# A change to a kernel

A Trainium2 kernel in raw Bass. Each change is traced through the code before it is run; then its result is given, and at the end why.

## The inputs

The reference program's inputs, by name, type and shape:

~~~text
L0_attn_x: float32 [2, 2048, 256]
L0_attn_Wq: float32 [256, 256]
L0_attn_Wk: float32 [256, 256]
L0_attn_Wv: float32 [256, 256]
L0_attn_Wg: float32 [256, 256]
L0_attn_Wo: float32 [256, 256]
L0_attn_Wb: float32 [256, 16]
L0_attn_Wa: float32 [256, 16]
L0_attn_dt_bias: float32 [16]
L0_attn_A_log: float32 [16]
L0_attn_norm_w: float32 [16]
L0_ffn_w_gate: int32 [768, 256]
L0_ffn_w_up: int32 [768, 256]
L0_ffn_w_down: int32 [256, 768]
L1_attn_Lambda_real: float32 [128]
L1_attn_Lambda_imag: float32 [128]
L1_attn_C_real: float32 [256, 128]
L1_attn_C_imag: float32 [256, 128]
L1_attn_param_D: float32 [256]
L1_attn_gamma: float32 [256]
L1_attn_beta: float32 [256]
L1_ffn_weights: float32 [256, 256]
L1_ffn_scale: float32 [256]
L1_ffn_bias: float32 [256]
~~~

## The kernel

This version passes the check below. Parts that the changes do not touch are left out, as marked.

~~~python
from contextlib import ExitStack
import concourse.bass as bass
from concourse import mybir
F32 = mybir.dt.float32
F32R = mybir.dt.float32r
I32 = mybir.dt.int32
ALU = mybir.AluOpType
ACT = mybir.ActivationFunctionType
AX_X = mybir.AxisListType.X
P = 128
DM = 256
KD = DM // P
HID = 768
MH = HID // P
NH, HD = 16, 16
G2 = NH * HD // P
BLK = 4
NT = 32
TB = 16
NBLK = NT // BLK
NG = NT * NH
CPG = 16
NLOAD = DM // CPG
TWO_PI_A = 6.28125
TWO_PI_B = 6.283185307179586 - 6.28125
N_CONST = 5 * P + 3 * 32 + 2 + 4 + 4
RSQRT_GUESS = 1597463007.0
ROUND = 12582912.0
# ... lines 29 to 32 left out
        self.eng, self.sem, self.n = eng, sem, 0
    def seq(self, ins):
        ins.then_inc(self.sem, 1)
        self.n += 1
        self.eng.wait_ge(self.sem, self.n)
# ... lines 38 to 43 left out
def rows_of(ap):
    return ap.rearrange("(k p) n -> p k n", p=P)
def all_rows(ap, n):
    return bass.AP(tensor=ap.tensor, offset=0, ap=[[0, P], [1, n]])
def rsqrt_start(v, own, val, y, t, src, times, eps):
    own.seq(v.tensor_scalar(val, src, times, eps, ALU.mult, ALU.add))
    own.seq(v.tensor_scalar(t.bitcast(I32), val.bitcast(I32), 1, None, ALU.logical_shift_right))
def rsqrt_dve(v, own, dst, val, y, t):
    for to in (y, y, dst):
        own.seq(v.tensor_tensor(t, y, y, ALU.mult))
        own.seq(v.scalar_tensor_tensor(out=t, in0=t, scalar=-0.5, in1=val, op0=ALU.mult, op1=ALU.mult))
        own.seq(v.scalar_tensor_tensor(out=to, in0=t, scalar=1.5, in1=y, op0=ALU.add, op1=ALU.mult))
def rsqrt_pool(g, own, dst, val, y, t):
    for to in (y, y, dst):
        own.seq(g.tensor_tensor(t, y, y, ALU.mult))
        own.seq(g.tensor_tensor(t, t, val, ALU.mult))
        own.seq(g.tensor_scalar(t, t, -0.5, 1.5, ALU.mult, ALU.add))
# ... lines 61 to 64 left out
def build(nc, io):
    ctx = ExitStack()
    with ctx:
        def sem(name):
            return ctx.enter_context(nc.semaphore(name))
        def sb(name, cols, dt=F32):
            return ctx.enter_context(nc.sbuf_tensor(name, [P, cols], dt))
        B = Box()
        B.io = io
        B.nc = nc
        B.psum = ctx.enter_context(nc.psum_tensor("psum", [P, 4096], F32))[:]
        B.bank = [B.psum[:, 512 * i:512 * i + 512] for i in range(8)]
        B.X_sb = sb("X", NT * DM)
        B.X = B.X_sb[:].rearrange("p (t d) -> p t d", t=NT)
        B.stats = sb("ln_stats", 6 * BLK)
        B.mean_var = sb("ln_mean_var", 2 * NT)
        B.MV = B.mean_var[:].rearrange("p (t two) -> p t two", two=2)
        B.rstd = sb("ln_rstd", NT)
        B.newton = sb("newton", 3 * NT)
        B.consts = sb("consts", N_CONST)
        c = B.consts
        B.ident, B.upto, B.after, B.head_diag, B.flip = (c[:, i * P:(i + 1) * P] for i in range(5))
        B.seen, B.unseen = c[:, 5 * P:5 * P + 32], c[:, 5 * P + 32:5 * P + 64]
        B.parity, B.block_rows = c[:, 5 * P + 64:5 * P + 66], c[:, 5 * P + 66:5 * P + 70]
        B.pair_diag, B.minus_rows = c[:, 5 * P + 70:5 * P + 102], c[:, 5 * P + 102:5 * P + 106]
        B.ident_sb, B.unseen_sb = sb("ident_r", P), sb("unseen_r", 32)
        B.ident_r, B.unseen_r = B.ident_sb[:].bitcast(F32R), B.unseen_sb[:].bitcast(F32R)
        B.w_gate = sb("w_gate", KD * HID)
        B.w_up = sb("w_up", KD * HID)
        B.w_down = sb("w_down", MH * DM)
        B.w_bin = sb("w_bin", KD * DM)
        B.pow_re = sb("pow_re", P + 1)
        B.pow_im = sb("pow_im", P + 1)
        B.neg_pow_im = sb("neg_pow_im", P + 1)
        B.into_re = sb("into_re", P)
        B.into_im = sb("into_im", P)
        B.C_re = sb("C_re", DM)
        B.C_im = sb("C_im", DM)
        B.step_im_neg = sb("step_im_neg", 1)
        B.taps_dram = nc.dram_tensor("taps_scratch", (DM, 2 * P), F32, kind="Internal")
        B.P_dram = nc.dram_tensor("within_scratch", (NT, 65536), F32, kind="Internal")
        B.T_dram = nc.dram_tensor("inverse_scratch", (NT, 65536), F32, kind="Internal")
        S = Box()
        S.phase = sem("phase_end")
        S.dve, S.pool, S.act = sem("dve_own"), sem("pool_own"), sem("act_own")
# ... lines 110 to 115 stand in the diff
        block = ctx.enter_context(nc.Block())
        plan = (("start", 0), ("ffn", 0), ("gates", 0), ("delta", 0), ("ffn", 1), ("binary", 0), ("space", 0), ("binary", 1))
        made = {}
        def phase_memory(kind, shape, within=None):
            mem = ExitStack()
            def take(name, cols):
                return mem.enter_context(nc.sbuf_tensor(f"{kind}_{name}", [P, cols], F32))[:]
# ... lines 123 to 130 left out
        both = phase_memory("both", shared_memory)
# ... lines 132 to 138 left out
        B.X2, B.MV2, B.rows = made["late"].X2, made["late"].MV2, made["late"].rows
        B.bias_parts, B.thirty_second = made["late"].bias_parts, made["late"].thirty_second
# ... lines 141 to 146 left out
        def tensor(eng):
            steps = {"start": start_tensor, "ffn": ffn_tensor, "gates": gates_tensor, "delta": delta_tensor, "binary": binary_tensor,
                     "space": space_tensor}
            for n, (kind, run) in enumerate(plan):
                steps[kind](eng, B, made[kind], S, run)
                phase_end(eng, n)
        def scalar(eng):
# ... lines 154 to 156 left out
            for n, (kind, run) in enumerate(plan):
                steps[kind](eng, own, B, made[kind], S, run)
                phase_end(eng, n)
        def vector(eng):
# ... lines 161 to 163 left out
            for n, (kind, run) in enumerate(plan):
                steps[kind](eng, own, B, made[kind], S, run)
                phase_end(eng, n)
        def gpsimd(eng):
# ... lines 168 to 170 left out
            for n, (kind, run) in enumerate(plan):
                steps[kind](eng, own, B, made[kind], S, run)
                phase_end(eng, n)
        def sync(eng):
            steps = {"start": start_sync, "gates": gates_sync, "delta": delta_sync, "binary": binary_sync, "space": space_sync}
            for n, (kind, run) in enumerate(plan):
# ... lines 177 to 183 left out
        block.gpsimd(gpsimd)
        block.sync(sync)
def start_sems(S, sem):
# ... lines 187 to 202 stand in the diff
    for b in range(NBLK):
# ... lines 204 to 310 stand in the diff
    own.seq(v.bn_aggr(MV[:, t, :], s))
def norm_factors(v, own, B, MV):
    val, y, t = (B.newton[:, k * NT:(k + 1) * NT] for k in range(3))
    rsqrt_start(v, own, val, y, t, MV[:, :, 1], 1.0, 1e-5)
    own.seq(v.tensor_scalar(y.bitcast(I32), t.bitcast(I32), -1.0, RSQRT_GUESS, ALU.mult, ALU.add))
    rsqrt_dve(v, own, B.rstd[:], val, y, t)
def normalize(v, B, dst, X, MV, t):
    return v.tensor_scalar(dst, X[:, t, :], MV[:, t, 0:1], B.rstd[:, t:t + 1], ALU.subtract, ALU.mult)
def ffn_sems(S, sem):
    S.xn, S.xt_ps, S.xt_hi, S.xt_lo = sem("f_xn"), sem("f_xt_ps"), sem("f_xt_hi"), sem("f_xt_lo")
    S.gate_mm, S.up_mm, S.silu = sem("f_gate_mm"), sem("f_up_mm"), sem("f_silu")
    S.hid, S.hid_hi, S.hid_lo = sem("f_hid"), sem("f_hid_hi"), sem("f_hid_lo")
    S.out_mm, S.x_new = sem("f_out_mm"), sem("f_x_new")
def ffn_memory(M, take):
    M.xn = take("xn", BLK * DM)
    M.XT = [[[take(f"XT{s}{hl}{k}", 512) for k in range(KD)] for hl in range(2)] for s in range(2)]
    M.H = [[take(f"H{s}{hl}", MH * 512) for hl in range(2)] for s in range(2)]
    M.silu = [take(f"silu{i}", 512) for i in range(3)]
    M.hid = [take(f"hid{i}", 512) for i in range(3)]
def turn_block(pe, B, S, xn, b, count):
    n = count + b
    pe.wait_ge(S.xn, n + 1)
    for k in range(KD):
        if n > 0:
            pe.wait_ge(S.xt_lo, 2 * (n - 1) + k + 1)
        for j in range(BLK):
            i = pe.transpose(B.bank[4 + k][:, j * P:(j + 1) * P], xn[:, j * DM + k * P:j * DM + (k + 1) * P], B.ident)
        i.then_inc(S.xt_ps, 1)
def ffn_order(gate_up, prep, down):
    prep(0)
    for b in range(NBLK):
        for m in range(MH):
# ... lines 343 to 348 left out
def ffn_tensor(pe, B, M, S, run):
    blocks = 0 if run == 0 else NBLK
    base, tiles = MH * blocks, BLK * blocks
    def prep(b):
        turn_block(pe, B, S, M.xn, b, blocks)
    def gate_up(b, m):
        n = MH * b + m
# ... lines 356 to 359 left out
        for w, bank, done in ((B.w_gate, B.bank[n % 2], S.gate_mm), (B.w_up, B.bank[2 + n % 2], S.up_mm)):
            if w is B.w_up and n >= 2:
                pe.wait_ge(S.hid, base + n - 1)
            for k in range(KD):
# ... lines 364 to 367 left out
    def down(b):
        pe.wait_ge(S.hid_lo, base + MH * b + MH)
        for j in range(BLK):
# ... lines 371 to 374 left out
            for m in range(MH):
                for hl in range(2):
                    i = pe.matmul(o, M.H[b % 2][hl][:, m * 512 + j * P:m * 512 + (j + 1) * P].bitcast(F32R),
                                  B.w_down[:, m * DM:(m + 1) * DM].bitcast(F32R), start=(m == 0 and hl == 0),
                                  stop=(m == MH - 1 and hl == 1))
            i.then_inc(S.out_mm, 1)
    ffn_order(gate_up, prep, down)
def ffn_scalar(a, own, B, M, S, run):
    blocks = 0 if run == 0 else NBLK
    base = MH * blocks
    def prep(b):
        for k in range(KD):
            a.wait_ge(S.xt_ps, 2 * (blocks + b) + k + 1)
            if b >= 2:
                a.wait_ge(S.up_mm, base + MH * (b - 1))
            a.activation(M.XT[b % 2][0][k].bitcast(F32R), B.bank[4 + k][:], ACT.Copy).then_inc(S.xt_hi, 1)
    def gate_up(b, m):
        n = MH * b + m
# ... lines 393 to 395 left out
        a.activation(M.silu[n % 3], B.bank[n % 2][:], ACT.Silu, scale=1.0 / 127.0).then_inc(S.silu, 1)
# ... lines 397 to 399 left out
def ffn_vector(v, own, B, M, S, run):
    blocks = 0 if run == 0 else NBLK
    base, tiles = MH * blocks, BLK * blocks
    norm_factors(v, own, B, B.MV)
    def prep(b):
# ... lines 405 to 410 left out
        for k in range(KD):
            v.wait_ge(S.xt_hi, 2 * n + k + 1)
            v.tensor_tensor(M.XT[b % 2][1][k].bitcast(F32R), B.bank[4 + k][:], M.XT[b % 2][0][k], ALU.subtract).then_inc(S.xt_lo, 1)
# ... lines 414 to 424 left out
    def down(b):
        for j in range(BLK):
            t = BLK * b + j
            v.wait_ge(S.out_mm, tiles + t + 1)
            v.scalar_tensor_tensor(out=B.X[:, t, :], in0=B.bank[6 + t % 2][:, 0:DM], scalar=0.5 / (127.0 * 127.0),
                                   in1=B.X[:, t, :], op0=ALU.mult, op1=ALU.add).then_inc(S.x_new, 1)
# ... lines 431 to 433 left out
def ffn_gpsimd(g, own, B, M, S, run):
# ... lines 435 to 438 left out
    def gate_up(b, m):
# ... lines 440 to 442 left out
        g.tensor_tensor(lo.bitcast(F32R), M.hid[n % 3], hi, ALU.subtract).then_inc(S.hid_lo, 1)
# ... lines 444 to 447 left out
    S.b_xn, S.b_xt_ps, S.b_xt, S.b_mm = sem("b_xn"), sem("b_xt_ps"), sem("b_xt"), sem("b_mm")
    S.b_clip, S.b_x, S.b_weights, S.rows_in = sem("b_clip"), sem("b_x"), sem("b_weights"), sem("rows_in")
    S.moved = [sem(f"moved{b}") for b in range(NBLK)]
def late_memory(M, take):
    M.X2 = take("X", NT * DM).rearrange("p (t d) -> p t d", t=NT)
    M.MV2 = take("mean_var", 2 * NT).rearrange("p (t two) -> p t two", two=2)
    M.rows = [take(f"{n}_row", DM) for n in ("scale", "bias", "gamma", "beta")]
    M.bias_parts, M.thirty_second = take("bias_parts", DM), take("thirty_second", P)
def binary_memory(M, take):
    M.xn = [take(f"xn{i}", BLK * DM) for i in range(2)]
    M.XT = [[take(f"XT{s}{k}", 512) for k in range(KD)] for s in range(3)]
    M.Y = [take(f"Y{i}", 2 * DM) for i in range(4)]
def binary_tensor(pe, B, M, S, run):
    blocks, pairs = run * NBLK, run * NT // 2
    def turn(b):
        pe.wait_ge(S.b_xn, blocks + b + 1)
        for k in range(KD):
            if blocks + b > 0:
                pe.wait_ge(S.b_xt, 2 * (blocks + b - 1) + k + 1)
            for j in range(BLK):
                i = pe.transpose(B.bank[4 + k][:, j * P:(j + 1) * P], M.xn[b % 2][:, j * DM + k * P:j * DM + (k + 1) * P], B.ident)
            i.then_inc(S.b_xt_ps, 1)
    def project(b):
        pe.wait_ge(S.b_xt, 2 * (blocks + b) + 2)
        pe.wait_ge(S.b_weights, 1)
        for h in range(2):
# ... lines 474 to 480 left out
            for j in range(2):
                for k in range(KD):
                    i = pe.matmul(o[:, j * DM:(j + 1) * DM], M.XT[b % 3][k][:, (2 * h + j) * P:(2 * h + j + 1) * P],
                                  B.w_bin[:, k * DM:(k + 1) * DM], start=False, stop=(k == KD - 1), skip_group_check=True)
# ... lines 485 to 491 left out
def binary_scalar(a, own, B, M, S, run):
    blocks, pairs = run * NBLK, run * NT // 2
    for b in range(NBLK):
        for k in range(KD):
# ... lines 496 to 498 left out
            a.activation(M.XT[b % 3][k], B.bank[4 + k][:], ACT.Copy).then_inc(S.b_xt, 1)
def binary_vector(v, own, B, M, S, run):
    blocks, pairs = run * NBLK, run * NT // 2
# ... lines 502 to 508 left out
    def weights():
        scale_row, bias_row = B.rows[0], B.rows[1]
        parts = B.bias_parts.bitcast(F32R)
        v.tensor_scalar(B.thirty_second[0:64, :].bitcast(F32R), B.ident[0:64, :], 0.0, 1.0 / 32, ALU.mult, ALU.add)
        v.wait_ge(S.rows_in, 64)
        for k in range(KD):
            w = B.w_bin[:, k * DM:(k + 1) * DM]
# ... lines 516 to 518 left out
        v.tensor_tensor(parts[32:64, :], bias_row[32:64, :], B.bias_parts[32:64, :], ALU.subtract).then_inc(S.b_weights, 1)
# ... lines 520 to 543 left out
def binary_gpsimd(g, own, B, M, S, run):
    pairs = run * NT // 2
    X = B.X if run == 0 else B.X2
    for p in range(NT // 2):
        g.wait_ge(S.b_clip, pairs + p + 1)
        x = X[:, 2 * p:2 * p + 2, :]
        g.tensor_tensor(x, M.Y[p % 4].rearrange("p (j n) -> p j n", j=2), x, ALU.add).then_inc(S.b_x, 1)
def binary_sync(e, B, M, S, run):
    pairs = run * NT // 2
    if run == 0:
        for r, name in zip(B.rows, ("scale", "bias", "gamma", "beta")):
            e.dma_start(r, all_rows(B.io[name], DM)).then_inc(S.rows_in, 16)
# ... lines 556 to 561 left out
                    e.dma_start(B.X2[to:to + 32, t:t + 2, :], src).then_inc(S.moved[b], 16)
        return
    out = B.io["out"].rearrange("(t p) d -> p t d", p=P)
# ... lines 565 to 570 stand in the diff
    S.w_in, S.wo_in, S.vec_in = sem("d_w_in"), sem("d_wo_in"), sem("d_vec_in")
    S.a_xn, S.a_xt_ps, S.a_xt, S.a_logit = sem("a_xn"), sem("a_xt_ps"), sem("a_xt"), sem("a_logit")
    S.a_expb, S.a_neg, S.a_exp1, S.a_plus = sem("a_expb"), sem("a_neg"), sem("a_exp1"), sem("a_plus")
    S.a_ln, S.a_decay, S.a_cum, S.a_sum = sem("a_ln"), sem("a_decay"), sem("a_cum"), sem("a_sum")
    S.a_sums, S.a_last = sem("a_sums"), sem("a_last")
def shared_memory(M, take):
    M.w_in = take("w_in", KD * (QKVG + 2 * NH)).rearrange("p (k n) -> p k n", k=KD)
    M.w_out = take("w_out", KD * DM)
    M.beta, M.adec, M.eg, M.ekd = (take(n, NG) for n in ("beta", "adec", "eg", "ekd"))
    M.egl = take("egl", NT * 8)
def gates_memory(M, take):
    M.vec = take("vec", 2 * NH + 1)
    M.dt_row, M.A_row, M.nw_col = M.vec[:, 0:NH], M.vec[:, NH:2 * NH], M.vec[:, 2 * NH:]
    M.hexp = take("hexp", G2 * P)
# ... lines 585 to 590 stand in the diff
        e.dma_start(M.w_in[:, :, o:o + c], rows_of(io[name])).then_inc(S.w_in, 16)
    e.dma_start(M.dt_row, all_rows(io["dt_bias"], NH)).then_inc(S.vec_in, 16)
# ... lines 593 to 599 stand in the diff
    for b in range(NBLK):
        pe.wait_ge(S.a_xn, b + 1)
        for k in range(KD):
            if b > 0:
                pe.wait_ge(S.a_xt, 2 * (b - 1) + k + 1)
            for j in range(BLK):
                i = pe.transpose(bank[k][:, j * P:(j + 1) * P], M.xn[:, j * DM + k * P:j * DM + (k + 1) * P], B.ident)
            i.then_inc(S.a_xt_ps, 1)
        pe.wait_ge(S.a_xt, 2 * b + 2)
        for j in range(BLK):
            t = BLK * b + j
            o = bank[4 + t // 16][:, (t % 16) * 32:(t % 16) * 32 + 32]
# ... lines 612 to 617 stand in the diff
    for t in range(NT):
        i = pe.matmul(bank[2][0:NH, 4 * t:4 * t + 4], M.adec[:, t * NH:(t + 1) * NH], B.block_rows, start=True, stop=True)
    i.then_inc(S.a_sum, 1)
# ... lines 621 to 625 left out
def gates_scalar(a, own, B, M, S, run):
    bank = B.bank
    for b in range(NBLK):
        if b > 0:
            a.wait_ge(S.a_logit, b)
# ... lines 631 to 636 stand in the diff
        src = bank[4 + hf][:].rearrange("p (t n) -> p t n", n=32)
        a.activation(dst, src[:, :, 0:NH], ACT.Exp, scale=-1.0).then_inc(S.a_expb, 1)
    a.wait_ge(S.vec_in, 64)
    a.activation(M.A_row, M.A_row, ACT.Exp)
    a.wait_ge(S.a_neg, 1)
    a.activation(M.wk[2], M.wk[2], ACT.Exp, scale=-1.0).then_inc(S.a_exp1, 1)
# ... lines 643 to 645 left out
    a.activation(M.eg, bank[0][:], ACT.Exp)
    a.wait_ge(S.a_cum, 2)
    a.activation(M.ekd, bank[1][:], ACT.Exp)
    a.wait_ge(S.a_sum, 1)
    a.activation(M.sums[0:NH, :], bank[2][0:NH, 0:P], ACT.Copy).then_inc(S.a_sums, 1)
    a.wait_ge(S.a_last, 1)
    a.activation(M.egl.rearrange("p (n g) -> p g n", g=G2), bank[3][:, 0:2 * P].rearrange("p (g n) -> p g n", g=G2), ACT.Exp)
def gates_vector(v, own, B, M, S, run):
    bank, seq = B.bank, own.seq
    norm_factors(v, own, B, B.MV)
    for b in range(NBLK):
        if b > 0:
            v.wait_ge(S.a_xt_ps, 2 * b)
# ... lines 659 to 664 stand in the diff
        dst = w1[:, hf * 256:hf * 256 + 256].rearrange("p (t n) -> p t n", n=NH)
        src = bank[4 + hf][:].rearrange("p (t n) -> p t n", n=32)
        v.wait_ge(S.a_expb, hf + 1)
        seq(v.tensor_tensor(dst, src[:, :, NH:], bcast_mid(M.dt_row, 16), ALU.add))
    seq(v.tensor_scalar(w2, w1, -1.0, None, ALU.mult))
    v.tensor_tensor(w2, w1, w2, ALU.max).then_inc(S.a_neg, 1)
    seq(v.tensor_scalar(w0, w0, 1.0, None, ALU.add))
    v.reciprocal(M.beta, w0)
# ... lines 673 to 675 left out
    v.tensor_scalar(w2, w2, 1.0, None, ALU.add).then_inc(S.a_plus, 1)
    v.wait_ge(S.a_ln, 1)
    seq(v.scalar_tensor_tensor(out=w2, in0=w1, scalar=0.0, in1=w2, op0=ALU.max, op1=ALU.add))
# ... lines 679 to 684 stand in the diff
SLOTS = NT + LAG_OUT + 1
HALF_SOLVE = 30
def delta_sems(S, sem):
    S.p_xn, S.p_xt_ps, S.p_xt, S.p_qk, S.p_vg = sem("p_xn"), sem("p_xt_ps"), sem("p_xt"), sem("p_qk"), sem("p_vg")
    S.p_sq, S.p_guess, S.p_rs, S.p_qn, S.p_kn = sem("p_sq"), sem("p_guess"), sem("p_rs"), sem("p_qn"), sem("p_kn")
    S.p_v, S.p_tanh, S.p_gate = sem("p_v"), sem("p_tanh"), sem("p_gate")
    S.p_kb, S.p_kg, S.p_kd, S.p_qg = sem("p_kb"), sem("p_kg"), sem("p_kd"), sem("p_qg")
    S.f_du, S.f_d, S.f_e, S.f_kq_ps, S.f_kb_ps = sem("f_du"), sem("f_d"), sem("f_e"), sem("f_kq_ps"), sem("f_kb_ps")
    S.f_mv, S.f_kbt, S.f_qgt, S.f_kk, S.f_pt, S.f_at = (sem(n) for n in "f_mv f_kbt f_qgt f_kk f_pt f_at".split())
    S.i_out, S.i_in = [sem("i_out0"), sem("i_out1")], [sem("i_in0"), sem("i_in1")]
    S.i_step, S.i_back = sem("i_step"), [sem("i_back0"), sem("i_back1")]
    S.i_diag = [sem("i_diag0"), sem("i_diag1")]
    S.u_pad, S.u_mm, S.u_ut, S.u_wt = sem("u_pad"), sem("u_mm"), sem("u_ut"), sem("u_wt")
    S.s_ws, S.s_y, S.s_b, S.s_bm, S.s_x = sem("s_ws"), sem("s_y"), sem("s_b"), sem("s_bm"), sem("s_x")
    S.s_wide0, S.s_wide1 = sem("s_wide0"), sem("s_wide1")
    S.s_e0, S.s_1, S.s_e1, S.s_o, S.zero = sem("s_e0"), sem("s_1"), sem("s_e1"), sem("s_o"), sem("zero")
    S.o_sq, S.o_sb, S.o_guess, S.o_rs, S.o_mul, S.o_gate = (sem(n) for n in "o_sq o_sb o_guess o_rs o_mul o_gate".split())
    S.o_t_ps, S.o_t, S.o_w, S.o_x = sem("o_t_ps"), sem("o_t"), sem("o_w"), sem("o_x")
def delta_memory(M, take):
    def some(name, n, cols):
        return [take(f"{name}{i}", cols) for i in range(n)]
    M.xn_t, M.xT_t, M.sq = take("xn_t", DM), take("xT_t", DM), take("sq", 512)
    M.ssq, M.rs, M.rs_work = take("ssq", 32), take("rs", 32), take("rs_work", 96)
    M.Kn, M.Qn, M.Kb, M.Qg = (take(n, DM) for n in ("Kn", "Qn", "Kb", "Qg"))
    M.VK, M.Kd, M.gate = some("VK", 6, 512), some("Kd", 7, DM), some("gate", 8, DM)
    M.DU, M.E, M.KbT, M.MV = take("DU", 512), take("E", 512), take("KbT", DM), take("MV", 1024)
    M.QgT, M.AT, M.PT = some("QgT", 6, DM), some("AT", 6, 512), take("PT", 512)
    M.PR, M.tmp = some("PR", 2, 1024), take("tmp", 256)
    M.T = some("T", 2, NH * P)
    M.pad, M.UT, M.WT = take("pad", 4 * DM), take("UT", DM), some("WT", 4, DM)
    M.S0, M.X1, M.S1, M.E0, M.E1, M.Bm = some("S0", 2, P), take("X1", P), take("S1", P), take("E0", P), take("E1", P), take("Bm", P)
    M.wide = some("wide", 2, 512)
    M.yq = [[take(f"y{i}_block{q}", DM) for q in range(4)] for i in range(2)]
    M.o_sb, M.o_sq, M.oT = take("o_sb", DM), take("o_sq", DM), take("oT", DM)
    M.o_ss, M.o_rs, M.o_work = take("o_ss", NH), take("o_rs", NH), take("o_work", 3 * NH)
# ... lines 720 to 727 left out
def at(stage, t, *more):
    if 0 <= t < NT:
        stage(t, *more)
def delta_sync(e, B, M, S, run):
# ... lines 732 to 757 left out
    for n in range(SLOTS):
        at(within_out, n - LAG_FORM)
        if n % 2 == 0:
            if 0 <= (n - 2) // 2 < NT // 2:
                pair_in((n - 2) // 2)
            if 0 <= (n - 4) // 2 < NT // 2:
                pair_back((n - 4) // 2)
def delta_tensor(pe, B, M, S, run):
    bank = B.bank
    def turn_x(t):
# ... lines 768 to 772 left out
        for k in range(KD):
            i = pe.transpose(bank[7][:, DM + k * P:DM + (k + 1) * P], M.xn_t[:, k * P:(k + 1) * P], B.ident)
# ... lines 775 to 831 left out
    def apply(t):
# ... lines 833 to 838 left out
        else:
            pe.wait_ge(S.f_at, NT)
# ... lines 841 to 946 left out
def delta_scalar(a, own, B, M, S, run):
    bank = B.bank
    def keep_xt(t):
# ... lines 950 to 954 left out
        a.activation(M.xT_t, bank[7][:, DM:], ACT.Copy).then_inc(S.p_xt, 1)
# ... lines 956 to 960 left out
    def keep_v(t):
# ... lines 962 to 964 left out
        a.activation(of_heads(M.VK[t % 6], 0), heads(bank[5][:, 0:DM]), ACT.Copy).then_inc(S.p_v, 1)
    def tanh_g(t):
# ... lines 967 to 969 left out
        a.activation(M.gate[t % 8], bank[5][:, DM:], ACT.Tanh, scale=0.5).then_inc(S.p_tanh, 1)
    def exp_decays(t):
# ... lines 972 to 974 left out
        a.activation(M.E, bank[0][:], ACT.Exp).then_inc(S.f_e, 1)
# ... lines 976 to 984 left out
    def keep_kb(t):
# ... lines 986 to 988 left out
        a.activation(M.KbT, bank[2][:, 0:DM], ACT.Copy).then_inc(S.f_kbt, 1)
    def keep_qg(t):
# ... lines 991 to 993 left out
        a.activation(M.QgT[t % 6], bank[2][:, DM:], ACT.Copy).then_inc(S.f_qgt, 1)
# ... lines 995 to 1007 left out
    def keep_ut(t):
# ... lines 1009 to 1011 left out
        a.activation(M.UT, bank[3][:, 0:DM], ACT.Copy).then_inc(S.u_ut, 1)
# ... lines 1013 to 1044 left out
    def keep_o(t):
# ... lines 1046 to 1051 left out
        a.activation(M.o_sb, bank[5][:, 0:DM], ACT.Copy).then_inc(S.o_sb, 1)
    def keep_ot(t):
# ... lines 1054 to 1056 left out
        a.activation(M.oT, bank[7][:, 0:DM], ACT.Copy).then_inc(S.o_t, 1)
# ... lines 1058 to 1076 left out
def delta_vector(v, own, B, M, S, run):
    bank, seq = B.bank, own.seq
# ... lines 1079 to 1087 left out
    def guess_qk(t):
        val, y, tmp = (M.rs_work[:, k * 32:(k + 1) * 32] for k in range(3))
        rsqrt_start(v, own, val, y, tmp, M.ssq, 1.0, 1e-6)
        v.tensor_scalar(y.bitcast(I32), tmp.bitcast(I32), -1.0, RSQRT_GUESS, ALU.mult, ALU.add).then_inc(S.p_guess, 1)
    def keep_gate(t):
# ... lines 1093 to 1095 left out
        v.scalar_tensor_tensor(out=gate, in0=gate, scalar=1.0, in1=bank[5][:, DM:], op0=ALU.add, op1=ALU.mult).then_inc(S.p_gate, 1)
# ... lines 1097 to 1127 left out
    def solve(n, first, end):
# ... lines 1129 to 1131 left out
        R = M.PR[m % 2]
        R3 = R.rearrange("p (c i) -> p c i", i=SUB)
        for k in range(first, end):
            k += 0 if n % 2 else HALF_SOLVE
            if k == 0:
                v.wait_ge(S.i_in[m % 2], 16 * (m // 2 + 1))
                v.memset(R[:, 0:1024:SUB + 1], 1.0).then_inc(S.i_step, 1)
# ... lines 1139 to 1153 left out
        both = B.psum[:, 3072:4096].rearrange("p (s n) -> p s n", s=2)[:, :, 0:2 * SUB].rearrange("p s (g c) -> p s g c", g=G2)
        v.tensor_tensor(M.Bm.rearrange("p (s g c) -> p s g c", s=2, g=G2), both,
                        B.pair_diag.unsqueeze(1).unsqueeze(1).to_broadcast([P, 2, G2, SUB]), ALU.mult).then_inc(S.s_bm, 1)
    def new_state(t, half):
        v.wait_ge(S.s_bm, 2 * t + half + 1)
        if half == 0:
            v.wait_ge(S.s_e0, t + 1)
            v.tensor_tensor(M.X1, M.E0, M.Bm, ALU.subtract).then_inc(S.s_x, 1)
        else:
# ... lines 1163 to 1165 left out
            v.tensor_tensor(M.S0[(t + 1) % 2], M.E1, M.Bm, ALU.add).then_inc(S.s_x, 1)
# ... lines 1167 to 1169 left out
    def guess_o(t):
        val, y, tmp = (M.o_work[:, k * NH:(k + 1) * NH] for k in range(3))
        rsqrt_start(v, own, val, y, tmp, M.o_ss, 1.0 / HD, 1e-5)
        v.tensor_scalar(y.bitcast(I32), tmp.bitcast(I32), -1.0, RSQRT_GUESS, ALU.mult, ALU.add).then_inc(S.o_guess, 1)
# ... lines 1174 to 1177 left out
    def add_o(t):
        v.wait_ge(S.o_w, t + 1)
        v.tensor_tensor(B.X[:, t, :], bank[7][:, DM:], B.X[:, t, :], ALU.add).then_inc(S.o_x, 1)
# ... lines 1181 to 1217 left out
def delta_gpsimd(g, own, B, M, S, run):
    seq = own.seq
# ... lines 1220 to 1235 left out
    def root_qk(t):
        val, y, tmp = (M.rs_work[:, k * 32:(k + 1) * 32] for k in range(3))
# ... lines 1238 to 1264 left out
    def fade_first(t):
        end = M.egl[:, 8 * t:8 * t + 8]
        if t > 0:
            g.wait_ge(S.s_x, 2 * t)
        g.tensor_tensor(states(M.E0), states(M.S0[t % 2]), bcast_last(end[:, 0:4], SUB), ALU.mult).then_inc(S.s_e0, 1)
    def middle_state(t):
# ... lines 1271 to 1274 left out
        g.tensor_tensor(M.S1, M.E0, M.Bm, ALU.add).then_inc(S.s_1, 1)
    def fade_second(t):
        end = M.egl[:, 8 * t:8 * t + 8]
        g.wait_ge(S.s_1, t + 1)
        g.tensor_tensor(states(M.E1), states(M.S1), bcast_last(end[:, 4:8], SUB), ALU.mult).then_inc(S.s_e1, 1)
    def root_o(t):
        val, y, tmp = (M.o_work[:, k * NH:(k + 1) * NH] for k in range(3))
        g.wait_ge(S.o_guess, t + 1)
        rsqrt_pool(g, own, M.o_rs, val, y, tmp).then_inc(S.o_rs, 1)
# ... lines 1284 to 1301 left out
    S.toep_in = [sem(f"toeplitz_in{i}") for i in range(4)]
    S.n_rstd, S.n_xn, S.n_flip, S.n_gamma, S.n_u = sem("n_rstd"), sem("n_xn"), sem("n_flip"), sem("n_gamma"), sem("n_u")
# ... lines 1304 to 1326 left out
def space_tensor(pe, B, M, S, run):
# ... lines 1328 to 1333 left out
    def into(k):
# ... lines 1335 to 1339 left out
        pe.matmul(bank[2 * (k % 2) + 1][:], B.into_im[:], u, start=True, stop=True).then_inc(S.st_mm, 1)
    def out(k):
# ... lines 1342 to 1347 left out
        pe.matmul(y, B.neg_pow_im[:, 1:P + 1], M.Z[k % 2][1], start=False, stop=True).then_inc(S.st_y, 1)
# ... lines 1349 to 1378 left out
def space_vector(v, own, B, M, S, run):
# ... lines 1380 to 1382 left out
    lam_re, lam_im = B.pow_re[:, P:P + 1], B.pow_im[:, P:P + 1]
    C_re, C_im = bcast_mid(B.C_re[:], 2), bcast_mid(B.C_im[:], 2)
# ... lines 1385 to 1388 left out
    def new_states(k):
# ... lines 1390 to 1401 left out
        v.scalar_tensor_tensor(out=cur[1], in0=prev[0], scalar=lam_im, in1=cur[1], op0=ALU.mult, op1=ALU.add).then_inc(S.st_new, 1)
    def products(k):
# ... lines 1404 to 1408 left out
        v.tensor_tensor(two(M.W[0]), C_im, two(im), ALU.mult).then_inc(S.z_w, 1)
        v.tensor_tensor(two(z[1]), C_re, two(im), ALU.mult)
        v.wait_ge(S.z_w, 2 * k - 1)
        v.tensor_tensor(z[0], z[0], M.W[0], ALU.subtract).then_inc(S.z_re, 1)
        v.tensor_tensor(two(M.W[1]), C_im, two(re), ALU.mult).then_inc(S.z_w, 1)
        v.wait_ge(S.z_w, 2 * k)
        v.tensor_tensor(z[1], z[1], M.W[1], ALU.add).then_inc(S.z_im, 1)
    def add_within(i):
# ... lines 1417 to 1419 left out
        v.tensor_tensor(xv, bank[6 + i % 2][:].rearrange("p (c t) -> p t c", t=NT), xv, ALU.add).then_inc(S.h_x, 1)
        v.wait_ge(S.h_x, i + 1)
    def add_between(k):
        x = both_of(B.X2, k)
        v.wait_ge(S.st_y, k)
        v.tensor_tensor(x, two(bank[4 + k % 2][:]), x, ALU.add).then_inc(S.st_x, 1)
# ... lines 1426 to 1444 left out
def space_gpsimd(g, own, B, M, S, run):
    beta_row = B.rows[3]
    for k in range(TB):
        u = both_of(M.U, k)
        g.wait_ge(S.n_gamma, k + 1)
        g.tensor_tensor(u, u, bcast_mid(beta_row, 2), ALU.add).then_inc(S.n_u, 1)
# ... lines 1451 to 1470 left out
def kernel(_launch=None, **inputs):
# ... lines 1472 to 1476 left out
    B, L, D = x.shape
# ... lines 1478 to 1485 left out
    io = {n: nc.dram_tensor(f"in_{n}", a.shape, mybir.dt.from_np(a.dtype), kind="ExternalInput").ap()
          for n, a in arrays.items()}
    io["out"] = nc.dram_tensor("out", (B * L, D), F32, kind="ExternalOutput").ap()
# ... lines 1489 to 1494 left out
~~~

## The check

Each version is built for the chip and then run in the instruction-level simulator with its race detector on. The run must end, and the outputs must be finite and agree with the reference within bounds. A version can fail by a data race, a semaphore race, a deadlock, NaN or inf, wrong values, a read of memory that it has not written, or a refusal by the build. The simulator fills memory that was never written with NaN and refuses most reads of bytes that still belong to an earlier tile. The race detector takes semaphore waits and drains, with what follows from them, as order. Queue order serves between TensorE's matmuls and transposes, except in the row-tile case below; on another engine it does not order a compute instruction's write after an earlier compute instruction's read, whatever the distance. It also counts as data races, when nothing orders them, two engines on one PSUM bank and 32-partition quadrant, reads included; two matmuls from different row tiles of one tiling mode into one bank and quadrant; and two Pool instructions in which different Q7 cores both read or both write the same 16 partitions, the cores being counted from each operand's start partition. A wait on an engine's compute instruction covers its earlier compute instructions. Most reads of SBUF or PSUM bytes last written under another tensor's name are refused, padding included.

## Change 1, to the kernel above

~~~diff
--- before.py
+++ after.py
@@ -110,6 +110,7 @@
         start_sems(S, sem)
         ffn_sems(S, sem)
         binary_sems(S, sem)
+        taps_sems(S, sem)
         gates_sems(S, sem)
         delta_sems(S, sem)
         space_sems(S, sem)
@@ -187,16 +188,9 @@
     S.consts_in = sem("consts_in")
     S.x_in = [sem(f"x_in{b}") for b in range(NBLK)]
     S.raw_in = [sem(f"raw_in{i}") for i in range(4)]
-    S.lam_in, S.skip_in = sem("lam_in"), sem("skip_in")
-    S.exp_lam, S.angle, S.sines = sem("exp_lam"), sem("angle"), sem("sines")
-    S.pow_ready, S.pow_turn, S.c_ready, S.tap_mm = sem("pow_ready"), sem("pow_turn"), sem("c_ready"), sem("tap_mm")
-    S.taps_ready, S.taps_out = sem("taps_ready"), sem("taps_out")
     S.out = sem("out_done")
 def start_memory(M, take):
     M.raw = [take("raw_gate", KD * HID), take("raw_up", KD * HID), take("raw_down", MH * DM), take("raw_bin", KD * DM)]
-    M.lam, M.Craw, M.work = take("lam", 2), take("Craw", 2 * DM), take("work", 24)
-    M.tmp, M.ctmp = take("tmp", 2 * P), take("ctmp", 2 * DM)
-    M.taps = take("taps", KD * 2 * P).rearrange("p (k n) -> p k n", k=KD)
 def start_sync(e, B, M, S, run):
     io = B.io
     e.dma_start(B.consts[:], io["consts"]).then_inc(S.consts_in, 16)
@@ -204,107 +198,30 @@
         for q in range(4):
             rows = bass.AP(tensor=io["x"].tensor, offset=((q % 2) * 2048 + (q // 2) * 32 + BLK * b * 64) * DM, ap=[[DM, 32], [64 * DM, BLK], [1, DM]])
             e.dma_start(B.X[32 * q:32 * q + 32, BLK * b:BLK * b + BLK, :], rows).then_inc(S.x_in[b], 16)
-    for i, (name, k) in enumerate((("w_gate", KD), ("w_up", KD), ("w_down", MH))):
-        raw = M.raw[i].bitcast(I32).rearrange("p (k n) -> p k n", k=k)
-        e.dma_start(raw, rows_of(io[name])).then_inc(S.raw_in[i], 16)
-    e.dma_start(M.raw[3].rearrange("p (k n) -> p k n", k=KD), rows_of(io["w_bin"])).then_inc(S.raw_in[3], 16)
-    e.dma_start(M.lam[:, 0:1], io["lam_re"].rearrange("(n a) -> n a", a=1)).then_inc(S.lam_in, 16)
-    e.dma_start(M.lam[:, 1:2], io["lam_im"].rearrange("(n a) -> n a", a=1)).then_inc(S.lam_in, 16)
-    e.dma_start(M.Craw[:, 0:DM], io["C_re"]).then_inc(S.lam_in, 16)
-    e.dma_start(M.Craw[:, DM:], io["C_im"]).then_inc(S.lam_in, 16)
-    e.dma_start(M.work[:, 16:18], io["param_D"]).then_inc(S.skip_in, 16)
-    e.wait_ge(S.taps_ready, KD)
-    e.dma_start(B.taps_dram.ap().rearrange("(k p) n -> p k n", p=P), M.taps).then_inc(S.taps_out, 16)
-    e.wait_ge(S.taps_out, 16)
 def start_gpsimd(g, own, B, M, S, run):
     for i, w in enumerate((B.w_gate, B.w_up, B.w_down)):
         g.wait_ge(S.raw_in[i], 16)
         own.seq(g.tensor_copy(w[:].bitcast(F32R), M.raw[i].bitcast(I32)))
 def start_scalar(a, own, B, M, S, run):
-    def col(k):
-        return M.work[:, k:k + 1]
-    a.wait_ge(S.lam_in, 64)
-    own.seq(a.activation(M.work[:, 0:2], M.lam, ACT.Exp))
-    a.activation(col(2), col(0), ACT.Exp, scale=-1.0).then_inc(S.exp_lam, 1)
-    a.wait_ge(S.angle, 1)
-    a.activation(col(5), col(4), ACT.Sin)
-    a.activation(col(6), col(4), ACT.Sin, scale=0.5).then_inc(S.sines, 1)
-    a.wait_ge(S.pow_turn, 1)
-    a.activation(B.into_re[:], B.bank[0][:, 0:P], ACT.Copy)
-    a.activation(B.into_im[:], B.bank[0][:, P:2 * P], ACT.Copy)
+    io = B.io
+    for i, (name, k) in enumerate((("w_gate", KD), ("w_up", KD), ("w_down", MH))):
+        raw = M.raw[i].bitcast(I32).rearrange("p (k n) -> p k n", k=k)
+        a.dma_start(raw, rows_of(io[name])).then_inc(S.raw_in[i], 16)
+    a.dma_start(M.raw[3].rearrange("p (k n) -> p k n", k=KD), rows_of(io["w_bin"])).then_inc(S.raw_in[3], 16)
 def start_tensor(pe, B, M, S, run):
     pe.wait_ge(S.consts_in, 16)
-    pe.wait_ge(S.pow_ready, 1)
-    pe.transpose(B.bank[0][:, 0:P], B.pow_re[:, 0:P], B.ident)
-    pe.transpose(B.bank[0][:, P:2 * P], B.pow_im[:, 0:P], B.ident).then_inc(S.pow_turn, 1)
-    pe.wait_ge(S.c_ready, 1)
-    for k in range(KD):
-        o = B.bank[1 + k][:, 0:P]
-        pe.matmul(o, B.C_re[:, k * P:(k + 1) * P], B.pow_re[:, 0:P], start=True, stop=False)
-        pe.matmul(o, B.C_im[:, k * P:(k + 1) * P], B.neg_pow_im[:, 0:P], start=False, stop=True).then_inc(S.tap_mm, 1)
 def start_vector(v, own, B, M, S, run):
-    seq = own.seq
-    def col(k):
-        return M.work[:, k:k + 1]
     v.wait_ge(S.consts_in, 16)
     v.tensor_copy(B.ident_r, B.ident)
     v.tensor_copy(B.unseen_r, B.unseen)
-    v.wait_ge(S.raw_in[3], 16)
-    seq(v.tensor_scalar(M.raw[3], M.raw[3], 0.0, 2.0, ALU.is_ge, ALU.mult))
-    v.tensor_scalar(B.w_bin[:], M.raw[3], -1.0, None, ALU.add)
-    v.wait_ge(S.exp_lam, 1)
-    seq(v.tensor_scalar(col(3), col(1), 1.0 / (TWO_PI_A + TWO_PI_B), ROUND, ALU.mult, ALU.add))
-    seq(v.tensor_scalar(col(3), col(3), -ROUND, None, ALU.add))
-    seq(v.scalar_tensor_tensor(out=col(4), in0=col(3), scalar=-TWO_PI_A, in1=col(1), op0=ALU.mult, op1=ALU.add))
-    seq(v.scalar_tensor_tensor(out=col(4), in0=col(3), scalar=-TWO_PI_B, in1=col(4), op0=ALU.mult, op1=ALU.add))
-    v.tensor_scalar(col(4), col(4), 3.1415925, -3.1415925, ALU.min, ALU.max).then_inc(S.angle, 1)
-    v.memset(B.pow_re[:, 0:1], 1.0)
-    v.memset(B.pow_im[:, 0:1], 0.0)
-    v.memset(M.taps, 0.0)
-    v.wait_ge(S.sines, 1)
-    seq(v.tensor_tensor(col(7), col(6), col(6), ALU.mult))
-    seq(v.tensor_scalar(col(7), col(7), -2.0, 1.0, ALU.mult, ALU.add))
-    v.tensor_tensor(B.pow_re[:, 1:2], col(7), col(2), ALU.mult)
-    seq(v.tensor_tensor(B.pow_im[:, 1:2], col(5), col(2), ALU.mult))
-    w = 1
-    while w < P:
-        R, I = B.pow_re[:, 1:1 + w], B.pow_im[:, 1:1 + w]
-        br, bi = B.pow_re[:, w:w + 1], B.pow_im[:, w:w + 1]
-        v.tensor_scalar(M.tmp[:, 0:w], I, bi, None, ALU.mult)
-        seq(v.tensor_scalar(M.tmp[:, P:P + w], I, br, None, ALU.mult))
-        v.scalar_tensor_tensor(out=B.pow_re[:, 1 + w:1 + 2 * w], in0=R, scalar=br, in1=M.tmp[:, 0:w], op0=ALU.mult, op1=ALU.subtract)
-        seq(v.scalar_tensor_tensor(out=B.pow_im[:, 1 + w:1 + 2 * w], in0=R, scalar=bi, in1=M.tmp[:, P:P + w], op0=ALU.mult, op1=ALU.add))
-        w *= 2
-    seq(v.tensor_scalar(B.step_im_neg[:], B.pow_im[:, P:P + 1], -1.0, None, ALU.mult))
-    v.tensor_scalar(B.neg_pow_im[:], B.pow_im[:], -1.0, None, ALU.mult).then_inc(S.pow_ready, 1)
-    seq(v.tensor_scalar(col(8), B.pow_re[:, 1:2], -1.0, None, ALU.add))
-    v.tensor_tensor(col(9), col(0), col(0), ALU.mult)
-    seq(v.tensor_tensor(col(10), col(1), col(1), ALU.mult))
-    seq(v.tensor_tensor(col(9), col(9), col(10), ALU.add))
-    seq(v.reciprocal(col(9), col(9)))
-    v.tensor_tensor(col(11), B.pow_im[:, 1:2], col(1), ALU.mult)
-    seq(v.tensor_tensor(col(12), col(8), col(0), ALU.mult))
-    seq(v.tensor_tensor(col(13), col(11), col(12), ALU.subtract))
-    seq(v.tensor_tensor(col(13), col(13), col(9), ALU.mult))
-    v.tensor_tensor(col(11), B.pow_im[:, 1:2], col(0), ALU.mult)
-    seq(v.tensor_tensor(col(12), col(8), col(1), ALU.mult))
-    seq(v.tensor_tensor(col(14), col(11), col(12), ALU.add))
-    seq(v.tensor_tensor(col(14), col(14), col(9), ALU.mult))
-    seq(v.tensor_scalar(col(14), col(14), -1.0, None, ALU.mult))
-    v.tensor_scalar(M.ctmp[:, 0:DM], M.Craw[:, DM:], col(14), None, ALU.mult)
-    seq(v.tensor_scalar(M.ctmp[:, DM:], M.Craw[:, DM:], col(13), None, ALU.mult))
-    seq(v.scalar_tensor_tensor(out=B.C_re[:], in0=M.Craw[:, 0:DM], scalar=col(13), in1=M.ctmp[:, 0:DM], op0=ALU.mult, op1=ALU.subtract))
-    v.scalar_tensor_tensor(out=B.C_im[:], in0=M.Craw[:, 0:DM], scalar=col(14), in1=M.ctmp[:, DM:], op0=ALU.mult, op1=ALU.add).then_inc(S.c_ready, 1)
-    v.wait_ge(S.skip_in, 16)
-    for k in range(KD):
-        v.wait_ge(S.tap_mm, k + 1)
-        seq(v.tensor_copy(M.taps[:, k, P:2 * P], B.bank[1 + k][:, 0:P]))
-        v.tensor_tensor(M.taps[:, k, P:P + 1], M.taps[:, k, P:P + 1], M.work[:, 16 + k:17 + k], ALU.add).then_inc(S.taps_ready, 1)
     for t in range(NT):
         if t % BLK == 0:
             v.wait_ge(S.x_in[t // BLK], 64)
+        if t == NT // 2:
+            v.wait_ge(S.raw_in[3], 16)
+            own.seq(v.tensor_scalar(M.raw[3], M.raw[3], 0.0, 2.0, ALU.is_ge, ALU.mult))
+            v.tensor_scalar(B.w_bin[:], M.raw[3], -1.0, None, ALU.add)
         tile_stats(v, own, B, B.X, B.MV, t)
-    v.wait_ge(S.taps_out, 16)
 def tile_stats(v, own, B, X, MV, t):
     s = B.stats[:, 6 * (t % BLK):6 * (t % BLK) + 6]
     own.seq(v.bn_stats(s, X[:, t, :]))
@@ -565,6 +482,113 @@
     for b in range(NBLK):
         e.wait_ge(S.b_x, pairs + 2 * (b + 1))
         e.dma_start(out[:, BLK * b:BLK * b + BLK, :], B.X2[:, BLK * b:BLK * b + BLK, :]).then_inc(S.out, 16)
+def taps_sems(S, sem):
+    S.lam_in, S.skip_in = sem("lam_in"), sem("skip_in")
+    S.exp_lam, S.angle, S.sines = sem("exp_lam"), sem("angle"), sem("sines")
+    S.pow_ready, S.pow_turn, S.c_ready, S.tap_mm = sem("pow_ready"), sem("pow_turn"), sem("c_ready"), sem("tap_mm")
+    S.taps_ready, S.taps_out = sem("taps_ready"), sem("taps_out")
+def taps_memory(M, take):
+    M.lam, M.Craw, M.work = take("lam", 2), take("Craw", 2 * DM), take("work", 24)
+    M.tmp, M.ctmp = take("tmp", 2 * P), take("ctmp", 2 * DM)
+    M.taps = take("taps", KD * 2 * P).rearrange("p (k n) -> p k n", k=KD)
+def taps_load(e, B, M, S):
+    io = B.io
+    e.dma_start(M.lam[:, 0:1], io["lam_re"].rearrange("(n a) -> n a", a=1)).then_inc(S.lam_in, 16)
+    e.dma_start(M.lam[:, 1:2], io["lam_im"].rearrange("(n a) -> n a", a=1)).then_inc(S.lam_in, 16)
+    e.dma_start(M.Craw[:, 0:DM], io["C_re"]).then_inc(S.lam_in, 16)
+    e.dma_start(M.Craw[:, DM:], io["C_im"]).then_inc(S.lam_in, 16)
+    e.dma_start(M.work[:, 16:18], io["param_D"]).then_inc(S.skip_in, 16)
+def taps_store(e, B, M, S):
+    e.wait_ge(S.taps_ready, KD)
+    e.dma_start(B.taps_dram.ap().rearrange("(k p) n -> p k n", p=P), M.taps).then_inc(S.taps_out, 16)
+    e.wait_ge(S.taps_out, 16)
+def taps_exponents(a, own, M, S):
+    a.wait_ge(S.lam_in, 64)
+    own.seq(a.activation(M.work[:, 0:2], M.lam, ACT.Exp))
+    a.activation(M.work[:, 2:3], M.work[:, 0:1], ACT.Exp, scale=-1.0).then_inc(S.exp_lam, 1)
+def taps_sines(a, M, S):
+    a.wait_ge(S.angle, 1)
+    a.activation(M.work[:, 5:6], M.work[:, 4:5], ACT.Sin)
+    a.activation(M.work[:, 6:7], M.work[:, 4:5], ACT.Sin, scale=0.5).then_inc(S.sines, 1)
+def taps_keep_powers(a, B, S):
+    a.wait_ge(S.pow_turn, 1)
+    a.activation(B.into_re[:], B.bank[6][:, 0:P], ACT.Copy)
+    a.activation(B.into_im[:], B.bank[6][:, P:2 * P], ACT.Copy)
+def taps_turn_powers(pe, B, S):
+    pe.wait_ge(S.pow_ready, 1)
+    pe.transpose(B.bank[6][:, 0:P], B.pow_re[:, 0:P], B.ident)
+    pe.transpose(B.bank[6][:, P:2 * P], B.pow_im[:, 0:P], B.ident).then_inc(S.pow_turn, 1)
+def taps_products(pe, B, S):
+    pe.wait_ge(S.c_ready, 1)
+    for k in range(KD):
+        o = B.bank[7][:, k * P:(k + 1) * P]
+        pe.matmul(o, B.C_re[:, k * P:(k + 1) * P], B.pow_re[:, 0:P], start=True, stop=False)
+        pe.matmul(o, B.C_im[:, k * P:(k + 1) * P], B.neg_pow_im[:, 0:P], start=False, stop=True).then_inc(S.tap_mm, 1)
+def taps_angle(v, own, B, M, S):
+    seq = own.seq
+    def col(k):
+        return M.work[:, k:k + 1]
+    v.wait_ge(S.exp_lam, 1)
+    seq(v.tensor_scalar(col(3), col(1), 1.0 / (TWO_PI_A + TWO_PI_B), ROUND, ALU.mult, ALU.add))
+    seq(v.tensor_scalar(col(3), col(3), -ROUND, None, ALU.add))
+    seq(v.scalar_tensor_tensor(out=col(4), in0=col(3), scalar=-TWO_PI_A, in1=col(1), op0=ALU.mult, op1=ALU.add))
+    seq(v.scalar_tensor_tensor(out=col(4), in0=col(3), scalar=-TWO_PI_B, in1=col(4), op0=ALU.mult, op1=ALU.add))
+    v.tensor_scalar(col(4), col(4), 3.1415925, -3.1415925, ALU.min, ALU.max).then_inc(S.angle, 1)
+    v.memset(B.pow_re[:, 0:1], 1.0)
+    v.memset(B.pow_im[:, 0:1], 0.0)
+    v.memset(M.taps, 0.0)
+def taps_double(v, own, B, M, first, end):
+    seq, w = own.seq, first
+    while w < end:
+        R, I = B.pow_re[:, 1:1 + w], B.pow_im[:, 1:1 + w]
+        br, bi = B.pow_re[:, w:w + 1], B.pow_im[:, w:w + 1]
+        v.tensor_scalar(M.tmp[:, 0:w], I, bi, None, ALU.mult)
+        seq(v.tensor_scalar(M.tmp[:, P:P + w], I, br, None, ALU.mult))
+        v.scalar_tensor_tensor(out=B.pow_re[:, 1 + w:1 + 2 * w], in0=R, scalar=br, in1=M.tmp[:, 0:w], op0=ALU.mult, op1=ALU.subtract)
+        seq(v.scalar_tensor_tensor(out=B.pow_im[:, 1 + w:1 + 2 * w], in0=R, scalar=bi, in1=M.tmp[:, P:P + w], op0=ALU.mult, op1=ALU.add))
+        w *= 2
+def taps_first_powers(v, own, B, M, S):
+    seq = own.seq
+    def col(k):
+        return M.work[:, k:k + 1]
+    v.wait_ge(S.sines, 1)
+    seq(v.tensor_tensor(col(7), col(6), col(6), ALU.mult))
+    seq(v.tensor_scalar(col(7), col(7), -2.0, 1.0, ALU.mult, ALU.add))
+    v.tensor_tensor(B.pow_re[:, 1:2], col(7), col(2), ALU.mult)
+    seq(v.tensor_tensor(B.pow_im[:, 1:2], col(5), col(2), ALU.mult))
+    taps_double(v, own, B, M, 1, 16)
+def taps_last_powers(v, own, B, M, S):
+    taps_double(v, own, B, M, 16, P)
+    own.seq(v.tensor_scalar(B.step_im_neg[:], B.pow_im[:, P:P + 1], -1.0, None, ALU.mult))
+    v.tensor_scalar(B.neg_pow_im[:], B.pow_im[:], -1.0, None, ALU.mult).then_inc(S.pow_ready, 1)
+def taps_weights(v, own, B, M, S):
+    seq = own.seq
+    def col(k):
+        return M.work[:, k:k + 1]
+    seq(v.tensor_scalar(col(8), B.pow_re[:, 1:2], -1.0, None, ALU.add))
+    v.tensor_tensor(col(9), col(0), col(0), ALU.mult)
+    seq(v.tensor_tensor(col(10), col(1), col(1), ALU.mult))
+    seq(v.tensor_tensor(col(9), col(9), col(10), ALU.add))
+    seq(v.reciprocal(col(9), col(9)))
+    v.tensor_tensor(col(11), B.pow_im[:, 1:2], col(1), ALU.mult)
+    seq(v.tensor_tensor(col(12), col(8), col(0), ALU.mult))
+    seq(v.tensor_tensor(col(13), col(11), col(12), ALU.subtract))
+    seq(v.tensor_tensor(col(13), col(13), col(9), ALU.mult))
+    v.tensor_tensor(col(11), B.pow_im[:, 1:2], col(0), ALU.mult)
+    seq(v.tensor_tensor(col(12), col(8), col(1), ALU.mult))
+    seq(v.tensor_tensor(col(14), col(11), col(12), ALU.add))
+    seq(v.tensor_tensor(col(14), col(14), col(9), ALU.mult))
+    seq(v.tensor_scalar(col(14), col(14), -1.0, None, ALU.mult))
+    v.tensor_scalar(M.ctmp[:, 0:DM], M.Craw[:, DM:], col(14), None, ALU.mult)
+    seq(v.tensor_scalar(M.ctmp[:, DM:], M.Craw[:, DM:], col(13), None, ALU.mult))
+    seq(v.scalar_tensor_tensor(out=B.C_re[:], in0=M.Craw[:, 0:DM], scalar=col(13), in1=M.ctmp[:, 0:DM], op0=ALU.mult, op1=ALU.subtract))
+    v.scalar_tensor_tensor(out=B.C_im[:], in0=M.Craw[:, 0:DM], scalar=col(14), in1=M.ctmp[:, DM:], op0=ALU.mult, op1=ALU.add).then_inc(S.c_ready, 1)
+def taps_keep(v, own, B, M, S):
+    v.wait_ge(S.skip_in, 16)
+    for k in range(KD):
+        v.wait_ge(S.tap_mm, k + 1)
+        own.seq(v.tensor_copy(M.taps[:, k, P:2 * P], B.bank[7][:, k * P:(k + 1) * P]))
+        v.tensor_tensor(M.taps[:, k, P:P + 1], M.taps[:, k, P:P + 1], M.work[:, 16 + k:17 + k], ALU.add).then_inc(S.taps_ready, 1)
 QKVG = 4 * DM
 SUB = 32
 def gates_sems(S, sem):
@@ -585,6 +609,7 @@
     M.sums = take("sums", P)
     M.xn, M.XT = take("xn", BLK * DM), [take("XT0", 512), take("XT1", 512)]
     M.wk = [take(f"wk{i}", NG) for i in range(3)]
+    taps_memory(M, take)
 def gates_sync(e, B, M, S, run):
     io = B.io
     for name, o, c in (("Wb", QKVG, NH), ("Wa", QKVG + NH, NH), ("Wq", 0, DM), ("Wk", DM, DM), ("Wv", 2 * DM, DM), ("Wg", 3 * DM, DM)):
@@ -593,7 +618,9 @@
     e.dma_start(M.A_row, all_rows(io["A_log"], NH)).then_inc(S.vec_in, 16)
     e.dma_start(M.nw_col, io["norm_w"]).then_inc(S.vec_in, 16)
     e.dma_start(M.hexp, io["hexp"]).then_inc(S.vec_in, 16)
+    taps_load(e, B, M, S)
     e.dma_start(M.w_out.rearrange("p (k n) -> p k n", k=KD), rows_of(io["Wo"])).then_inc(S.wo_in, 16)
+    taps_store(e, B, M, S)
 def gates_tensor(pe, B, M, S, run):
     bank = B.bank
     pe.wait_ge(S.w_in, 96)
@@ -612,6 +639,10 @@
             for k in range(KD):
                 i = pe.matmul(o, M.XT[k][:, j * P:(j + 1) * P], M.w_in[:, k, QKVG:], start=(k == 0), stop=(k == KD - 1))
         i.then_inc(S.a_logit, 1)
+        if b == 5:
+            taps_turn_powers(pe, B, S)
+        if b == 6:
+            taps_products(pe, B, S)
     pe.wait_ge(S.a_decay, 1)
     pe.matmul(bank[0][:], B.upto, M.adec, start=True, stop=True).then_inc(S.a_cum, 1)
     pe.matmul(bank[1][:], B.after, M.adec, start=True, stop=True).then_inc(S.a_cum, 1)
@@ -631,6 +662,12 @@
         for k in range(KD):
             a.wait_ge(S.a_xt_ps, 2 * b + k + 1)
             a.activation(M.XT[k], bank[k][:], ACT.Copy).then_inc(S.a_xt, 1)
+        if b == 0:
+            taps_exponents(a, own, M, S)
+        if b == 1:
+            taps_sines(a, M, S)
+        if b == 6:
+            taps_keep_powers(a, B, S)
     a.wait_ge(S.a_logit, NBLK)
     for hf in range(2):
         dst = M.wk[0][:, hf * 256:hf * 256 + 256].rearrange("p (t n) -> p t n", n=NH)
@@ -659,6 +696,15 @@
         for j in range(BLK):
             i = normalize(v, B, M.xn[:, j * DM:(j + 1) * DM], B.X, B.MV, BLK * b + j)
         i.then_inc(S.a_xn, 1)
+        if b == 1:
+            taps_angle(v, own, B, M, S)
+        if b == 2:
+            taps_first_powers(v, own, B, M, S)
+        if b == 3:
+            taps_last_powers(v, own, B, M, S)
+        if b == 4:
+            taps_weights(v, own, B, M, S)
+    taps_keep(v, own, B, M, S)
     w0, w1, w2 = M.wk
     v.wait_ge(S.vec_in, 64)
     for hf in range(2):
@@ -679,6 +725,7 @@
     seq(v.tensor_scalar(w2, w2, -1.0, None, ALU.mult))
     v.tensor_tensor(M.adec.rearrange("p (t n) -> p t n", n=NH), w2.rearrange("p (t n) -> p t n", n=NH),
                     bcast_mid(M.A_row, NT), ALU.mult).then_inc(S.a_decay, 1)
+    v.wait_ge(S.taps_out, 16)
 def gates_gpsimd(g, own, B, M, S, run):
     pass
 LAG_FORM, LAG_PAD, LAG_APPLY, LAG_SCAN, LAG_OUT = 1, 4, 5, 6, 7
~~~

### Trace

1. Hunks in order.
 - `build`: adds `taps_sems(S, sem)`.
 - `start_sems` and `start_memory`: lose the tap semaphores and `lam, Craw, work, tmp, ctmp, taps`.
 - `start_sync`: loses the four raw loads, the tap loads and the tap store.
 - `start_scalar`: now issues the raw loads on its own queue. `start_tensor` keeps one wait.
 - `start_vector`: loses the tap arithmetic, and the `raw[3]` work moves to `t == NT // 2`.
 - New `taps_*` functions: the same arithmetic in pieces. The transposes go to bank 6 (was bank 0) and both tap products to bank 7 (were banks 1 and 2).
 - `gates_memory`: calls `taps_memory`.
 - `gates_sync`: adds `taps_load` and `taps_store`.
 - `gates_tensor`, `gates_scalar`, `gates_vector`: call the pieces at chosen values of `b`. The vector engine waits on `taps_out` last.

2. Names and space. The removed semaphores are all made again in `taps_sems` under the same names, so their number does not grow. `gates_memory` grows by 2 + 512 + 24 + 256 + 512 + 512 = 1818 columns, about 7.1 KiB. `ffn_memory` has 1024 + 4096 + 12288 + 1536 + 1536 = 20480 columns. The printed parts of gates (33 + 256 + 128 + 1024 + 1024 + 1536, plus 1818) and of `shared_memory` (2112 + 512 + 2048 + 256) come to about 10.7k. How the phases overlay is left out, so the total cannot be formed; the growth gives no printed reason for a refusal.

3. Start phase: does anything lose its wait? `raw_in[0..2]` are still awaited by gpsimd, each for one DMA of 16. `raw_in[3]` is awaited at t = 16, before `own.seq(v.tensor_scalar(M.raw[3], ...))`, and that wait orders the `w_bin` write behind it. Each `x_in[b]` receives 4 × 16 = 64 and is awaited at t = 4b. `consts_in` is awaited by PE and vector. The later `own.seq` calls in `tile_stats` cover the `w_bin` write. A DMA issued from ACT is HWDGE and has no cast here, so it is legal. Every start DMA is awaited by some engine before that engine's phase end.

4. Is any tap byte read before it is written? `lam` and `Craw` get 64 on `lam_in`, which ACT awaits in `taps_exponents`. The vector engine follows through `exp_lam`, which also covers `Craw`. Work columns 0 to 2 come from ACT, 3 and 4 from `taps_angle`, 5 and 6 from `taps_sines`, 7 to 14 from the vector engine, and 16 and 17 from the DMA behind `skip_in`. The left half of `taps` comes from `v.memset(M.taps, 0.0)` and the right half from `taps_keep`. All are written first under their new gates names.

5. Could the splitting deadlock? Trips by hand:
 - b = 0: vector sets `a_xn` to 1, PE turns, ACT copies, then ACT waits for `lam_in` and raises `exp_lam`.
 - b = 1: vector waits for `a_xt_ps` 2, raises `a_xn` to 2, and `taps_angle` waits for `exp_lam`. ACT needs `a_logit` 1 and `a_xt_ps` 3 and 4, both reachable, then waits for `angle`.
 - b = 2: vector waits for `a_xt_ps` 4 and normalizes before `sines`, which ACT raises after its b = 1 copies.
 - b = 3: raises `pow_ready`. b = 4: raises `c_ready`.
 - PE after b = 5 waits for `pow_ready`, and after b = 6 for `c_ready`. Both come from vector trips that need at most `a_xt_ps` 8, that is PE's trip 3.
 - ACT after b = 6 waits for `pow_turn`, raised by PE after its trip 5.
 - b = 7: vector waits for `a_xt_ps` 14, from PE's trip 6 transposes.
 The last trip also clears: `tap_mm` 1 and 2 come from PE after trip 6, then `taps_ready` 2, the store, and `taps_out` 16. No cycle appears.

6. Do the pieces keep vector's own order? `taps_first_powers` ends its doubling with `seq`, so the steps at 16, 32 and 64 see finished powers. The in-place reuse of `M.tmp` is behind a `seq` at every doubling. The write of `neg_pow_im` carries `pow_ready`, and its wait on PE covers the earlier instructions. Normalizing between the pieces writes only `M.xn`.

7. Bank 6. PE writes columns 0 to 255 with two transposes, and the second raises `pow_turn`. ACT reads after `a.wait_ge(S.pow_turn, 1)`. Printed gates code uses banks 0, 1, 2, 3 and `4 + t // 16`, that is 4 and 5, so nobody printed shares bank 6. Lines 621 to 625 are left out, but `gates_scalar` reads bank 3 after `a_last`. This access is ordered.

8. Bank 7, where two separate banks became one. PE runs, after b = 6:
 - k = 0: two matmuls into `B.bank[7][:, 0:128]`, the second raising `tap_mm` to 1.
 - k = 1: two matmuls into `B.bank[7][:, 128:256]`, raising it to 2.
 Vector in `taps_keep` at k = 0 waits `v.wait_ge(S.tap_mm, k + 1)`, which is 1, and issues `v.tensor_copy(M.taps[:, 0, P:2 * P], B.bank[7][:, 0:128])`. That reads all 128 partitions of bank 7 while PE may be writing columns 128 to 255 of the same bank.
 Does something else hold vector until the k = 1 matmuls are done? Its last wait on PE before this is `a_xt_ps` 14 at b = 7, raised by PE's b = 6 transposes, which precede `taps_products`. `skip_in` comes from a DMA. `own` counts only vector. `tap_mm` 1 is raised by the last k = 0 matmul and says nothing of those after it.
 In the other direction, PE waits for `c_ready` only, long before this copy. So the k = 0 read and the k = 1 writes are unordered either way.

9. Do disjoint columns excuse it? They do not. The Trainium skill's PSUM page says a TensorE write and a VectorE read in one bank and 32-partition quadrant collide even at disjoint columns, and that the guard must go by bank and quadrant rather than by address. Here all four quadrants are shared. In the old code `B.bank[1 + k]` put k = 1 in bank 2 while vector read bank 1, so the wait on `k + 1` sufficed there.
 The second `start=True` clears bits over the bank, but group 0 is complete and its data stays, so no value error follows from that.

10. The remaining places: vector's k = 1 read waits for `tap_mm` 2, after all the products. The store waits for both `taps_ready` increments and vector waits for `taps_out`. `into_re` and `into_im` are written in gates and the printed uses are in space, phases later.

11. Weighing. Deadlock, unwritten reads and lost waits all close. What remains is step 8: vector's first tap copy and PE's second pair of tap matmuls in bank 7, with no order between them. The missing order holds on every schedule, and the check counts two engines on one bank and quadrant as a data race. The forecast is a data race reported in gates.

Verdict before the run: it fails with a data race (chance of passing: 5 in 100).

### Result

The version failed with a data race.

~~~text
PsumBankConflict: PSUM bank conflict (core 0): DVE READ(psum) and the earlier PE WRITE(psum) both use PSUM bank 7, partitions 0-31, and nothing orders them: the earlier instruction is PE instruction #950 and engine DVE is only synchronized with PE instructions through #948.
Prior Instruction I-1195 :  PE Matmult out=[dt.float32@psum_set+3712:[[4096, 128], [1, 128]]] in=[dt.float32@neg_pow_im_set:[[129, 128], [1, 128]], dt.float32@C_im_set+128:[[256, 128], [1, 128]]] start_tensor_calc=False stop_tensor_calc=True tile_size=(128, 128) tile_position=(0, 0)  update:S[tap_mm]++1
Current Instruction I-15535 : DVE TensorCopy wait:S[tap_mm]>=1 out=[dt.float32@gates_taps_set+128:[[512, 128], [1, 128]]] in=[dt.float32@psum_set+3584:[[4096, 128], [1, 128]]]  update:S[dve_own]++1
~~~

## Trying a fix

Step 8 found this: PE #950 is the closing k = 1 matmul on columns 128 to 255, while DVE, ordered only through #948, copies columns 0 to 127 after `tap_mm` 1. The repair can hold the first copy until both products finish; waiting for `KD` does so within one bank.

~~~diff
--- before.py
+++ after.py
@@ -587,5 +587,5 @@
     v.wait_ge(S.skip_in, 16)
     for k in range(KD):
-        v.wait_ge(S.tap_mm, k + 1)
+        v.wait_ge(S.tap_mm, KD)
         own.seq(v.tensor_copy(M.taps[:, k, P:2 * P], B.bank[7][:, k * P:(k + 1) * P]))
         v.tensor_tensor(M.taps[:, k, P:P + 1], M.taps[:, k, P:P + 1], M.work[:, 16 + k:17 + k], ALU.add).then_inc(S.taps_ready, 1)
~~~

Each copy now waits for `tap_mm` 2, raised by PE's last tap matmul, so no tap write to bank 7 remains when vector reads it. PE never waits on a tap copy between its two products, so no cycle arises. The second `start=True` leaves the finished first product's data intact. Names, space and counts stay unchanged. The remaining risk is a second fault hidden by this one, such as a missing order in the moved powers or in left-out lines. Chance of passing: 90 in 100.

The patched version passed the check.

The run confirms that waiting for `tap_mm` 2 puts both vector copies after all tap writes to bank 7, and that no second fault shows; the patched version was not run on a chip. The patch cures the fault. It gives up any overlap of the first copy with the k = 1 pair. Having PE wait for `taps_ready` 1 before the k = 1 pair, with vector's wait left at `k + 1`, would be another place to mend; it was not run. The two cannot be combined: with vector waiting for `tap_mm` 2 before its first copy, each engine would wait for the other.

## Why change 1 failed

The deciding rule is the check's: two engines may not use one PSUM bank and 32-partition quadrant without an order between them. Before the change `B.bank[1 + k]` kept the two products in separate banks, so a wait on `k + 1` covered every tap matmul in the bank being read.

A chip would be harmed if the accesses overlap: the Trainium skill's PSUM page reports `PSUM_COLLISION` and colliding reads returning wrong data (not run here).

The trace in hindsight. Step 8 decided it, and step 9 rightly denied that disjoint columns help. Step 2's space total and step 7's remark on bank 3 met left-out lines, and both said so. The first result shows that the build accepted the space and that the run reached `taps_keep`, so steps 2 and 5 hold up to there. The patched version ran to its end with the same schedule of pieces, which bears out step 5's finding of no deadlock.

To carry over. When results move from separate PSUM banks into column ranges of one bank, check that every TensorE write to that bank, in a quadrant that the reader touches, is ordered before or after the read. A per-result count orders only the writes up to its own result, not those to the neighbouring columns that follow.
